# A change to a kernel

A Trainium2 kernel in Tile for eight cores. Each change is traced through the code before it is run; then its result is given, and at the end why.

## The inputs

From the reference program:

~~~python
kernel_name = 'mk_prb_d1_jaxref_r4_74f626'
~~~

The reference program's inputs, by name, type and shape, before any split over the cores:

~~~text
L0_attn_x: bfloat16 [2, 2048, 256]
L0_attn_W_in: bfloat16 [768, 256]
L0_attn_W_out: bfloat16 [256, 256]
L0_ffn_ln_w: bfloat16 [256]
L0_ffn_ln_b: bfloat16 [256]
L0_ffn_router_w: bfloat16 [256, 8]
L0_ffn_gate_w: bfloat16 [8, 256, 512]
L0_ffn_up_w: bfloat16 [8, 256, 512]
L0_ffn_down_w: bfloat16 [8, 512, 256]
L0_ffn_sh_gate: bfloat16 [256, 512]
L0_ffn_sh_up: bfloat16 [256, 512]
L0_ffn_sh_down: bfloat16 [512, 256]
~~~

## The kernel

This version passes the check below.

~~~python
import numpy as np
import ml_dtypes
from concourse import mybir
import concourse.bass as bass
from concourse.libnrt import CoreAddress
from concourse.replica_groups import get_dma_mask_from_physical, logical_to_physical_core_id
BF = mybir.dt.bfloat16
FH = mybir.dt.float16
F32 = mybir.dt.float32
I32 = mybir.dt.int32
U32 = mybir.dt.uint32
AF = mybir.ActivationFunctionType
ALU = mybir.AluOpType
AX = mybir.AxisListType
NT = 4
NE = 8
BS = 64
NOV = 7
NSLOT = (NE + NOV) * BS
R2 = float(np.sqrt(2.0))
def input_shard_spec():
    return {"L0_attn_x": ("core_a", ("core_b", "hbm"), None)}
def _consts():
    j = np.arange(6, dtype=np.float32)
    alpha = (j + 1.0) ** (-1.5)
    tail = np.flip(np.cumsum(np.flip(alpha)))
    b = np.concatenate([np.zeros(1, np.float32), tail[1:].astype(np.float32), np.zeros(5, np.float32)])
    beta = (b / b.sum()).astype(np.float64)[1:6] * np.array([1, 1, 4, 1, 4.0])
    k = np.arange(128)
    ident = np.eye(128)
    strict = (k[:, None] < k[None, :]).astype(np.float64)
    mask = np.ones((128, 256))
    mask[:, :128] = (k[:, None] <= k[None, :])
    sel = np.zeros((128, 4, 65))
    sel[:, 0, [0, 32, 64]] = 1.0 / 256
    sel[:, 1, [0, 32, 64]] = -1.0
    sel[64, 2, 64] = -1.0
    sel[32, 3, 32] = -1.0
    cb = np.concatenate([ident, sel.reshape(128, 260), strict, mask], 1).astype(ml_dtypes.bfloat16)
    rev = np.tile(np.arange(8, 0, -1.0), (128, 1))
    a = np.tile(np.arange(8) * 64.0, (128, 1))
    jthr = np.tile((np.arange(7) + 1) * 64.0, (128, 1))
    jidx = np.tile(np.arange(7) * 1.0, (128, 1))
    one8 = np.ones((128, 8))
    bet = np.tile(np.repeat(beta, 2), (128, 1))
    pcol = k[:, None] + 128.0 * np.arange(8)[None, :]
    bcol = np.zeros((128, 1))
    bcol[:80, 0] = np.repeat(beta, 16)
    betb = np.tile(np.repeat(beta, 16), (128, 1))
    ch = (k[:, None] // 16 == np.arange(8)[None, :]).astype(np.float16)
    neg1 = -np.ones((128, 1))
    cf = np.concatenate([rev, a, jthr, jidx, one8, bet, pcol, bcol, neg1, betb], 1).astype(np.float32)
    msk = np.zeros((8, 128, 8), np.float32)
    for p in range(8):
        for r in range(8):
            if r // 4 == p // 4 and r < p:
                msk[p, :, r] = 1.0
    return cb, ch, cf, msk, beta
def kernel(tc, ins, outs):
    nc = tc.nc
    out = outs[0]
    V, S, G, T = nc.vector, nc.scalar, nc.gpsimd, nc.tensor
    cb_np, ch_np, cf_np, msk_np, beta = _consts()
    cb_d = nc.inline_tensor(cb_np, "cbf")
    ch_d = nc.inline_tensor(ch_np, "cfh")
    cf_d = nc.inline_tensor(cf_np, "cff")
    msk_d = nc.inline_tensor(msk_np, "cmsk")
    groups = [list(range(8))]
    with tc.sbuf_pool(name="sb", bufs=1) as sb, \
         tc.psum_pool(name="pst", bufs=2) as pst, \
         tc.psum_pool(name="psm", bufs=4) as psm, \
         tc.psum_pool(name="psf", bufs=1) as psf, \
         tc.tile_pool(name="dr", bufs=1, space=bass.MemoryType.DRAM) as dr:
        x = sb.tile([128, NT, 256], BF, name="x")
        xin = ins["L0_attn_x"][0].rearrange("(t p) d -> p t d", p=128)
        for h in range(2):
            nc.sync.dma_start(out=x[:, 2 * h:2 * h + 2], in_=xin[:, 2 * h:2 * h + 2])
        ca_ = sb.tile([128, 388], BF, name="ca_")
        nc.scalar.dma_start(out=ca_[:], in_=cb_d[:, 0:388])
        cb = sb.tile([128, 384], BF, name="cb")
        wio = sb.tile([128, 8, 256], BF, name="wio", tag="b4k")
        nc.sync.dma_start(out=wio[:, 0:6], in_=ins["L0_attn_W_in"].rearrange("(c p) d -> p c d", p=128))
        nc.sync.dma_start(out=cb[:], in_=cb_d[:, 388:772])
        rt = sb.tile([128, 2, NE], BF, name="rt")
        lw = sb.tile([128, 2], BF, name="lw")
        lb = sb.tile([128, 2], BF, name="lb")
        nc.sync.dma_start(out=rt[:], in_=ins["L0_ffn_router_w"].rearrange("(k p) e -> p k e", p=128))
        with nc.allow_non_contiguous_dma(reason="two tiny vectors"):
            nc.sync.dma_start(out=lw[:], in_=ins["L0_ffn_ln_w"].rearrange("(k p) -> p k", p=128))
            nc.sync.dma_start(out=lb[:], in_=ins["L0_ffn_ln_b"].rearrange("(k p) -> p k", p=128))
        wbc = sb.tile([128, 256], BF, name="wbc")
        bbc = sb.tile([128, 256], BF, name="bbc")
        nc.sync.dma_start(out=wbc[:], in_=ins["L0_ffn_ln_w"][:].partition_broadcast(128))
        nc.sync.dma_start(out=bbc[:], in_=ins["L0_ffn_ln_b"][:].partition_broadcast(128))
        cf = sb.tile([128, cf_np.shape[1]], F32, name="cf")
        nc.sync.dma_start(out=cf[:], in_=cf_d[:, :])
        ch = sb.tile([128, ch_np.shape[1]], FH, name="ch")
        nc.sync.dma_start(out=ch[:], in_=ch_d[:, :])
        shg = sb.tile([128, 2, 512], BF, name="shg")
        shu = sb.tile([128, 2, 512], BF, name="shu")
        shd = sb.tile([128, 4, 256], BF, name="shd")
        nc.sync.dma_start(out=shg[:], in_=ins["L0_ffn_sh_gate"].rearrange("(k p) f -> p k f", p=128))
        nc.sync.dma_start(out=shu[:], in_=ins["L0_ffn_sh_up"].rearrange("(k p) f -> p k f", p=128))
        nc.sync.dma_start(out=shd[:], in_=ins["L0_ffn_sh_down"].rearrange("(c p) d -> p c d", p=128))
        nc.sync.dma_start(out=wio[:, 6:8], in_=ins["L0_attn_W_out"].rearrange("(c p) d -> p c d", p=128))
        pid = nc.sync.partition_id()
        msk = sb.tile([128, 8], F32, name="msk")
        nc.sync.dma_start(out=msk[:], in_=msk_d[bass.ds(pid, 1)].rearrange("a p r -> (a p) r"))
        W = sb.tile([128, NE, 3072], BF, name="W")
        for e in range(NE):
            nc.sync.dma_start(out=W[:, e, 0:1024].rearrange("p (k f) -> p k f", k=2),
                              in_=ins["L0_ffn_gate_w"][e].rearrange("(k p) f -> p k f", p=128))
            nc.sync.dma_start(out=W[:, e, 1024:2048].rearrange("p (k f) -> p k f", k=2),
                              in_=ins["L0_ffn_up_w"][e].rearrange("(k p) f -> p k f", p=128))
            nc.sync.dma_start(out=W[:, e, 2048:3072].rearrange("p (c d) -> p c d", c=4),
                              in_=ins["L0_ffn_down_w"][e].rearrange("(c p) d -> p c d", p=128))
        ident = ca_[:, 0:128]
        strict = cb[:, 0:128]
        mask = cb[:, 128:384]
        ones = cb[:, 256:384]
        selb = ca_[:, 128:388].rearrange("p (a b) -> p a b", a=4)
        cor = sb.tile([128, 2, 65], FH, name="cor")
        G.tensor_copy(cor[:], selb[:, 2:4])
        identh = sb.tile([128, 128], FH, name="identh")
        identf = sb.tile([128, 128], F32, name="identf")
        iota_ = sb.tile([128, NSLOT], FH, name="iota")
        maskh_ = sb.tile([128, 256], FH, name="maskh")
        iota = iota_[:]
        maskh = maskh_[:]
        onesh = maskh_[:, 128:256]
        o = [0]
        def take(n):
            o[0] += n
            return cf[:, o[0] - n:o[0]]
        rev, cA, jthr, jidx, one8, bet10, pcol, bcol, neg1, betb = [take(n) for n in (8, 8, 7, 7, 8, 10, 8, 1, 1, 80)]
        warm = sb.tile([128, 1], F32, name="warm")
        G.memset(warm[:], 0.0)
        S.activation(warm[:], warm[:], AF.Silu)
        mhalf = sb.tile([128, 2, NT], F32, name="mhalf")
        G.memset(mhalf[:], -0.5)
        Sf = sb.tile([128, NT, 5, 16], F32, name="Sf")
        onesf = sb.tile([128, 1], F32, name="onesf")
        G.memset(onesf[:], 1.0)
        mine = sb.tile([128, 16], F32, name="mine")
        G.memset(mine[:], 0.0)
        F4 = dict(tag="f4", bufs=11)
        wz = sb.tile([128, 512], BF, name="wz", tag="tr")
        V.memset(wz[:], 0.0)
        pf = [psf.tile([128, 2, 256], F32, name=f"pf{i}") for i in range(2)]
        scr = [a[:].rearrange("p a b -> p (a b)") for a in pf]
        def dummy(n):
            for i in range(n):
                T.matmul(scr[1], lhsT=wz[:, 0:128], rhs=wz[:], start=True, stop=True)
        ms = tc.manual_schedule(engines={mybir.EngineType.PE, mybir.EngineType.Pool, mybir.EngineType.DVE, mybir.EngineType.Activation})
        ms.__enter__()
        dummy(6)
        st = sb.tile([128, NT, 6], F32, name="st")
        mv = sb.tile([128, NT, 2], F32, name="mv")
        for t in range(NT):
            V.bn_stats(st[:, t, :], x[:, t, :])
        for t in range(NT):
            V.bn_aggr(mv[:, t, :], st[:, t, :])
        mean = mv[:, :, 0]
        var = mv[:, :, 1]
        v2 = sb.tile([128, 2, NT], F32, name="v2")
        xT = sb.tile([128, 2, 512], BF, name="xT")
        ps = pst.tile([128, 2, 512], BF, name="tp")
        for k in range(2):
            for t in range(NT):
                T.transpose(ps[:, k, t * 128:(t + 1) * 128], x[:, t, k * 128:(k + 1) * 128], ident)
        V.tensor_scalar(v2[:, 0, :], var, 1e-5, None, op0=ALU.add)
        V.tensor_copy(xT[:, 0, :], ps[:, 0, :])
        V.scalar_tensor_tensor(v2[:, 1, :], v2[:, 0, :], 1e-5, var, op0=ALU.mult, op1=ALU.add)
        V.tensor_copy(xT[:, 1, :], ps[:, 1, :])
        rs = sb.tile([128, 2, NT], F32, name="rs")
        G.tensor_tensor(rs[:, 1], v2[:, 1], mhalf[:, 1], op=ALU.pow)
        G.tensor_tensor(rs[:, 0], v2[:, 0], mhalf[:, 0], op=ALU.pow)
        rs4 = sb.tile([128, NT], F32, name="rs4")
        G.tensor_scalar(rs4[:], rs[:, 0], 0.25, None, op0=ALU.mult)
        G.iota(iota, [[1, NSLOT]], base=0, channel_multiplier=0, allow_small_or_imprecise_dtypes=True)
        G.tensor_copy(identf[:], ident)
        G.tensor_copy(identh[:], ident)
        G.tensor_copy(maskh, mask)
        WT = sb.tile([128, 2, 1024], BF, name="WT")
        for k in range(2):
            ps = pst.tile([128, 768], BF, name="tp")
            for c in (2, 3, 4, 5, 0, 1):
                T.transpose(ps[:, c * 128:(c + 1) * 128], wio[:, c, k * 128:(k + 1) * 128], ident)
            if k == 0:
                S.copy(WT[:, k, 0:768], ps[:])
            else:
                V.tensor_copy(WT[:, k, 0:768], ps[:])
        mr = sb.tile([65, 512], FH, name="mr")
        mh = sb.tile([65, 512], FH, name="mh")
        sr = sb.tile([65, 768], FH, name="sr")
        sh_ = sb.tile([65, 768], FH, name="sh_")
        pm = scr[0][0:65, :]
        def rowsum(o_, i, rhs, last):
            for k in range(2):
                T.matmul(o_, lhsT=selb[:, i], rhs=rhs(k), start=(k == 0), stop=(last and k == 1))
        rowsum(pm, 0, lambda k: xT[:, k, :], True)
        pm2_ = psm.tile([128, 512], F32, name="mm")
        pm2 = pm2_[0:65, :]
        rowsum(pm2, 0, lambda k: xT[:, k, :], False)
        S.copy(mh[:], pm)
        HI, LO = 1.0 - 1e-6, -1.0 + 1e-6
        TK = [sb.tile([128, 1024], F32, name=f"TK{p}", **F4) for p in range(5)]
        vv = sb.tile([128, NT, 256], BF, name="vv")
        wr = sb.tile([128, 2, 2, NE], F32, name="wr")
        whl = sb.tile([128, 2, 2, 2, NE], BF, name="whl")
        V.tensor_tensor(wr[:, :, 0], rt[:], lw[:].unsqueeze(2).to_broadcast([128, 2, NE]), op=ALU.mult)
        V.tensor_tensor(wr[:, :, 1], rt[:], lb[:].unsqueeze(2).to_broadcast([128, 2, NE]), op=ALU.mult)
        nf = sb.tile([128, NT, 256], BF, name="nf", tag="nf")
        def z1(t):
            V.tensor_scalar(nf[:, t, :], x[:, t, :], mv[:, t, 0:1], rs[:, 1, t:t + 1], op0=ALU.subtract, op1=ALU.mult)
        V.tensor_copy(whl[:, :, 0], wr[:])
        z1(0)
        V.tensor_tensor(whl[:, :, 1], wr[:], whl[:, :, 0], op=ALU.subtract)
        for t in (1, 2, 3):
            z1(t)
        pkv = []
        def main(t):
            ps = psm.tile([128, 512], F32, name="mm")
            pkv.append(ps)
            for k in range(2):
                T.matmul(ps[:], lhsT=xT[:, k, t * 128:(t + 1) * 128], rhs=WT[:, k, 256:768], start=(k == 0), stop=False)
        def rank3(t):
            ps = pkv[t]
            T.matmul(ps[:], lhsT=mr[:, t * 128:(t + 1) * 128], rhs=sr[:, 256:768], start=False, stop=True)
            S.activation(TK[0][:, t * 256:(t + 1) * 256], ps[:, 0:256], AF.Copy, scale=rs4[:, t:t + 1])
            S.activation(vv[:, t, :], ps[:, 256:512], AF.Copy, scale=rs[:, 0, t:t + 1])
        pw_ = scr[1][0:65, :]
        rowsum(pw_, 1, lambda k: WT[:, k, 256:768], True)
        pr = psm.tile([128, 6, 2, NE], F32, name="mm")
        for t in range(NT):
            for k in range(2):
                T.matmul(pr[:, t], lhsT=xT[:, k, t * 128:(t + 1) * 128], rhs=whl[:, k, :, 0], start=(k == 0), stop=(k == 1))
        for k in range(2):
            T.matmul(pr[:, 4:6], lhsT=ones, rhs=whl[:, k], start=(k == 0), stop=(k == 1))
        S.copy(sh_[:, 256:768], pw_)
        T.matmul(pm2, lhsT=cor[0:65, 0], rhs=mh[:], start=False, stop=True)
        S.copy(mr[:], pm2)
        rowsum(pm, 1, lambda k: WT[:, k, 256:768], False)
        T.matmul(pm, lhsT=cor[0:65, 1], rhs=sh_[:, 256:768], start=False, stop=True)
        S.copy(sr[:, 256:768], pm)
        main(0)
        main(1)
        s1c0 = sb.tile([128, 2, NE], F32, name="s1c0")
        lg = sb.tile([128, NT, NE], F32, name="lg")
        B3 = [128, NT, NE]
        mx = sb.tile([128, NT], F32, name="mx")
        sc = sb.tile([128, NT], F32, name="sc")
        eq = sb.tile([128, NT, NE], F32, name="eq")
        m2 = sb.tile([128, NT], F32, name="m2")
        oh = sb.tile([128, NT, NE], BF, name="oh")
        def nmul(w_, op, a, b):
            V.tensor_tensor(nf[:, a:b], nf[:, a:b], w_[:].unsqueeze(1).to_broadcast([128, b - a, 256]), op=op)
        V.tensor_copy(s1c0[:], pr[:, 4])
        nmul(wbc, ALU.mult, 0, 1)
        V.tensor_tensor(s1c0[:], pr[:, 5], s1c0[:], op=ALU.add)
        nmul(bbc, ALU.add, 0, 1)
        V.tensor_tensor(lg[:], mean.unsqueeze(2).to_broadcast(B3), s1c0[:, 0:1, :].to_broadcast(B3), op=ALU.mult)
        nmul(wbc, ALU.mult, 1, 2)
        V.tensor_tensor(lg[:], pr[:, 0:4, 0, :], lg[:], op=ALU.subtract)
        nmul(bbc, ALU.add, 1, 2)
        V.tensor_tensor(lg[:], pr[:, 0:4, 1, :], lg[:], op=ALU.add)
        nmul(wbc, ALU.mult, 2, 3)
        V.tensor_tensor(lg[:], lg[:], rs[:, 1, :].unsqueeze(2).to_broadcast(B3), op=ALU.mult)
        nmul(bbc, ALU.add, 2, 3)
        V.tensor_tensor(lg[:], lg[:], s1c0[:, 1:2, :].to_broadcast(B3), op=ALU.add)
        nmul(wbc, ALU.mult, 3, 4)
        V.tensor_reduce(mx[:], lg[:], axis=AX.X, op=ALU.max)
        nmul(bbc, ALU.add, 3, 4)
        V.tensor_tensor(eq[:], lg[:], mx[:].unsqueeze(2).to_broadcast(B3), op=ALU.is_equal)
        ra = sb.tile([128, 2, NT], F32, name="ra")
        V.scalar_tensor_tensor(ra[:, 0], mean, -1.0, rs[:, 0], op0=ALU.mult, op1=ALU.mult)
        V.tensor_tensor(eq[:], eq[:], rev.unsqueeze(1).to_broadcast(B3), op=ALU.mult)
        V.tensor_scalar(ra[:, 1], rs[:, 0], 1.0, None, op0=ALU.add)
        V.tensor_reduce(m2[:], eq[:], axis=AX.X, op=ALU.max)
        V.tensor_tensor(oh[:], rev.unsqueeze(1).to_broadcast(B3), m2[:].unsqueeze(2).to_broadcast(B3), op=ALU.is_equal)
        nfT = sb.tile([128, 2, 512], BF, name="nfT")
        rank3(0)
        main(2)
        rank3(1)
        ps = pst.tile([128, 2, 512], BF, name="tp")
        for k in range(2):
            for t in range(NT):
                T.transpose(ps[:, k, t * 128:(t + 1) * 128], nf[:, t, k * 128:(k + 1) * 128], ident)
        V.tensor_copy(nfT[:].rearrange("p k s -> p (k s)"), ps[:].rearrange("p k s -> p (k s)"))
        rank3(2)
        S.activation(sc[:], mx[:], AF.Tanh, scale=0.5)
        V.tensor_scalar(sc[:], sc[:], 0.5, 0.5, op0=ALU.mult, op1=ALU.add)
        main(3)
        rank3(3)
        pk = pst.tile([128, NT + 1, NE], F32, name="tp")
        for t in range(NT):
            T.matmul(pk[:, NT, :], lhsT=ones, rhs=oh[:, t, :], start=(t == 0), stop=(t == NT - 1))
        for t in range(NT):
            for t2 in range(t):
                T.matmul(pk[:, t, :], lhsT=ones, rhs=oh[:, t2, :], start=(t2 == 0), stop=False)
            T.matmul(pk[:, t, :], lhsT=strict, rhs=oh[:, t, :], start=(t == 0), stop=True)
        B7 = [128, NE, NOV]
        B78 = [128, NOV, NE]
        g7 = sb.tile([128, NE, NOV], F32, name="g7")
        g8 = sb.tile([128, NOV, NE], F32, name="g8")
        ob = sb.tile([128, NE], F32, name="ob")
        cum = sb.tile([128, NE], F32, name="cum")
        bv = sb.tile([128, NE], F32, name="bv")
        ab = sb.tile([128, NE], F32, name="ab")
        sl = sb.tile([128, NT, NE], F32, name="sl")
        slf = sb.tile([128, NT], F32, name="slf")
        slh = sb.tile([128, NT], FH, name="slh")
        slb = sb.tile([128, 512], FH, name="slb")
        eb = sb.tile([128, NOV], F32, name="eb")
        ebi = sb.tile([128, NOV], I32, name="ebi")
        ebi2 = sb.tile([128, NOV], I32, name="ebi2")
        V.tensor_scalar(TK[0][:], TK[0][:], HI, LO, op0=ALU.min, op1=ALU.max)
        V.tensor_tensor(g7[:], pk[:, NT, :].unsqueeze(2).to_broadcast(B7), jthr.unsqueeze(1).to_broadcast(B7), op=ALU.is_gt)
        V.tensor_reduce(ob[:], g7[:], axis=AX.X, op=ALU.add)
        V.tensor_tensor_scan(cum[:], one8, ob[:], 0.0, op0=ALU.mult, op1=ALU.add)
        V.tensor_tensor(bv[:], cum[:], ob[:], op=ALU.subtract)
        V.tensor_tensor(g8[:], cum[:].unsqueeze(1).to_broadcast(B78), jidx.unsqueeze(2).to_broadcast(B78), op=ALU.is_le)
        V.tensor_scalar(bv[:], bv[:], 64.0, 448.0, op0=ALU.mult, op1=ALU.add)
        V.tensor_reduce(eb[:], g8[:], axis=AX.X, op=ALU.add)
        V.tensor_tensor(ab[:], cA, bv[:], op=ALU.subtract)
        V.tensor_scalar(ebi[:], eb[:], 7.0, None, op0=ALU.min)
        V.scalar_tensor_tensor(sl[:], pk[:, 0:NT, :], 64.0, ab[:].unsqueeze(1).to_broadcast(B3), op0=ALU.is_lt, op1=ALU.mult)
        V.tensor_tensor(sl[:], pk[:, 0:NT, :], sl[:], op=ALU.add)
        sq = [sb.tile([128, 1024], F32, name=n_, **F4) for n_ in ("sqk", "w4k", "ddk")]
        hs = sb.tile([128, 4, 512], BF, name="hs", **F4)
        sg4 = []
        def shared(c):
            pg = psm.tile([128, 512], F32, name="mm")
            for k in range(2):
                T.matmul(pg[:], lhsT=shg[:, k, c * 128:(c + 1) * 128], rhs=nfT[:, k, :], start=(k == 0), stop=(k == 1))
            pu = psm.tile([128, 512], F32, name="mm")
            for k in range(2):
                T.matmul(pu[:], lhsT=shu[:, k, c * 128:(c + 1) * 128], rhs=nfT[:, k, :], start=(k == 0), stop=(k == 1))
            sg = sb.tile([128, 512], BF, name="sg", tag="sg", bufs=2)
            S.activation(sg[:], pg[:], AF.Silu)
            sg4.append((pu, sg))
        def hsm(c):
            pu, sg = sg4[c]
            V.tensor_tensor(hs[:, c, :], pu[:], sg[:], op=ALU.mult)
        P = sb.tile([128, NT, NSLOT], BF, name="P", tag="P8")
        def perm(t):
            V.tensor_scalar(P[:, t, :], iota, slf[:, t:t + 1], sc[:, t:t + 1], op0=ALU.is_equal, op1=ALU.mult)
        shared(0)
        shared(1)
        S.activation(sq[0][:], TK[0][:], AF.Square, scale=R2)
        hsm(0)
        V.tensor_tensor(sl[:], sl[:], bv[:].unsqueeze(1).to_broadcast(B3), op=ALU.add)
        hsm(1)
        V.tensor_tensor(sl[:], sl[:], oh[:], op=ALU.mult)
        shared(2)
        shared(3)
        V.tensor_scalar(TK[1][:], sq[0][:], -1.0, None, op0=ALU.add)
        V.tensor_reduce(slf[:], sl[:], axis=AX.X, op=ALU.add)
        V.tensor_copy(slh[:], slf[:])
        hsm(2)
        perm(0)
        perm(1)
        hsm(3)
        perm(2)
        perm(3)
        ps = pst.tile([128, 2, 256], BF, name="tp")
        for k in range(2):
            for c in range(2):
                T.transpose(ps[:, k, c * 128:(c + 1) * 128], wio[:, 6 + c, k * 128:(k + 1) * 128], ident)
        S.copy(WT[:, :, 768:1024], ps[:])
        TV = sb.tile([128, 5, NT, 256], BF, name="TV")
        vflat = vv[:].rearrange("p t c -> p (t c)")
        tr = sb.tile([128, 64, 8], F32, name="tr", tag="tr")
        def tv(eng, p):
            eng.tensor_tensor(TV[:, p].rearrange("p t c -> p (t c)"), TK[p][:], vflat, op=ALU.mult)
        def hsumP(p):
            k4 = TK[p][:].rearrange("p (a d) -> p a d", d=16)
            G.tensor_tensor(tr[:], k4[:, :, 0:8], k4[:, :, 8:16], op=ALU.add)
            G.tensor_tensor(tr[:, :, 0:4], tr[:, :, 0:4], tr[:, :, 4:8], op=ALU.add)
            G.tensor_tensor(tr[:, :, 0:2], tr[:, :, 0:2], tr[:, :, 2:4], op=ALU.add)
            t4 = tr[:].rearrange("p (a h) d -> p a h d", h=16)
            G.tensor_tensor(Sf[:, :, p, :], t4[:, :, :, 0], t4[:, :, :, 1], op=ALU.add)
        def hsumV(p):
            V.tensor_reduce(Sf[:, :, p, :], TK[p][:].rearrange("p (a h d) -> p a h d", h=16, d=16), axis=AX.X, op=ALU.add)
        allt = sb.tile([128, 8, 16], F32, name="allt")
        exch = tc.collective(replica_groups=groups, shared_outs=[allt[:]], sems=1)
        cc = exch.__enter__()
        tv(G, 0)
        hsumP(0)
        tv(G, 1)
        hsumP(1)
        def f4(n_, dt=F32):
            return sb.tile([128, 1024], dt, name=n_, **F4)
        TQ = [f4("TQ0"), f4("TQ1"), None, None, None]
        sqq = [f4("sqq"), f4("w4q"), None]
        TQ[2] = f4("TQ2")
        sqq[2] = f4("ddq")
        TQ[3] = f4("TQ3")
        TQ[4] = f4("TQ4")
        TL = [f4(f"TL{p}", FH) for p in range(5)]
        TH = [sb.tile([128, 1024], FH, name=f"TH{p}", tag="th", bufs=5) for p in range(5)]
        pq_ = scr[1][0:65, 0:256]
        rowsum(pq_, 1, lambda k: WT[:, k, 0:256], True)
        pq2 = scr[0][0:65, 0:256]
        rowsum(pq2, 1, lambda k: WT[:, k, 0:256], False)
        S.copy(sh_[:, 0:256], pq_)
        prs = psm.tile([128, 512], F32, name="mm")
        for t in range(NT):
            T.matmul(prs[:, t * 128:(t + 1) * 128], lhsT=rs4[:, t:t + 1].to_broadcast([128, 128]), rhs=identf, start=True, stop=True)
        rbc = sb.tile([128, 512], F32, name="rbc")
        S.copy(rbc[:], prs[:])
        T.matmul(pq2, lhsT=cor[0:65, 1], rhs=sh_[:, 0:256], start=False, stop=True)
        S.copy(sr[:, 0:256], pq2)
        pqs = []
        for h in range(2):
            ps = psm.tile([128, 512], F32, name="mm")
            pqs.append(ps)
            hsl = slice(h * 128, (h + 1) * 128)
            for k in range(2):
                T.matmul(ps[:], lhsT=WT[:, k, hsl], rhs=xT[:, k, :], start=(k == 0), stop=False)
        V.scalar_tensor_tensor(TK[2][:], TK[1][:], -0.5, TK[0][:], op0=ALU.add, op1=ALU.mult)
        for h in range(2):
            hsl = slice(h * 128, (h + 1) * 128)
            T.matmul(pqs[h][:], lhsT=sr[:, hsl], rhs=mr[:], start=False, stop=True)
            V.tensor_tensor(TQ[0][:, h * 512:(h + 1) * 512], pqs[h][:], rbc[:], op=ALU.mult)
        S.activation(sq[1][:], TK[1][:], AF.Square, scale=R2)
        S.activation(TK[3][:], sq[1][:], AF.Identity, bias=neg1, scale=1.0)
        tv(G, 2)
        tv(G, 3)
        V.scalar_tensor_tensor(sq[2][:], sq[1][:], -0.5, TK[1][:], op0=ALU.add, op1=ALU.subtract)
        V.tensor_scalar(TQ[0][:], TQ[0][:], HI, LO, op0=ALU.min, op1=ALU.max)
        V.tensor_tensor(TK[4][:], sq[2][:], TK[0][:], op=ALU.mult)
        tv(V, 4)
        xsT = sb.tile([128, 2, NSLOT], BF, name="xsT")
        for c0, c1 in ((0, 512), (512, NSLOT)):
            for k in range(2):
                ps = psm.tile([128, c1 - c0], F32, name="mm")
                for t in range(NT):
                    T.matmul(ps[:], lhsT=nf[:, t, k * 128:(k + 1) * 128], rhs=P[:, t, c0:c1], start=(t == 0), stop=(t == NT - 1))
                S.copy(xsT[:, k, c0:c1], ps[:])
        psl = pst.tile([128, 512], F32, name="tp")
        for t in range(NT):
            T.matmul(psl[:, t * 128:(t + 1) * 128], lhsT=slh[:, t:t + 1].to_broadcast([128, 128]), rhs=identh[:], start=True, stop=True)
        S.copy(slb[:], psl[:])
        for t in range(NT):
            for c in range(4):
                T.matmul(pf[t // 2][:, t % 2, :], lhsT=hs[:, c, t * 128:(t + 1) * 128], rhs=shd[:, c, :], start=(c == 0 and t % 2 == 0), stop=False)
        def wov(j):
            w_ = sb.tile([128, 3072], BF, name="wov", tag="wov", bufs=3)[:] if j < 3 else W[:, j - 3, :]
            er = nc.sync.value_load((ebi if j < 3 else ebi2)[0:1, j:j + 1], min_val=0, max_val=7)
            nc.sync.dma_start(out=w_[:, 0:1024].rearrange("p (k f) -> p k f", k=2),
                              in_=ins["L0_ffn_gate_w"][bass.ds(er, 1)].rearrange("a (k p) f -> p (a k) f", p=128))
            nc.sync.dma_start(out=w_[:, 1024:2048].rearrange("p (k f) -> p k f", k=2),
                              in_=ins["L0_ffn_up_w"][bass.ds(er, 1)].rearrange("a (k p) f -> p (a k) f", p=128))
            nc.sync.dma_start(out=w_[:, 2048:3072].rearrange("p (c d) -> p c d", c=4),
                              in_=ins["L0_ffn_down_w"][bass.ds(er, 1)].rearrange("a (c p) d -> p (a c) d", p=128))
            return w_
        wo_ = [wov(j) for j in range(3)]
        def wgt(b, o_, n_):
            if b < NE:
                return W[:, b, o_:o_ + n_]
            return wo_[b - NE][:, o_:o_ + n_]
        def gu(i):
            blks = [2 * i, 2 * i + 1] if i < 7 else [14]
            nb = len(blks)
            pg = psm.tile([128, 2, 4, BS], F32, name="mm")
            pu = psm.tile([128, 2, 4, BS], F32, name="mm")
            for pp, off in ((pg, 0), (pu, 1024)):
                for j, b in enumerate(blks):
                    for c in range(4):
                        for k in range(2):
                            T.matmul(pp[:, j, c, :], lhsT=wgt(b, off + k * 512 + c * 128, 128), rhs=xsT[:, k, b * BS:(b + 1) * BS], start=(k == 0), stop=(k == 1))
            sg = sb.tile([128, 2, 4, BS], BF, name="sgr", tag="sg", bufs=2)
            hb = sb.tile([128, 2, 4, BS], BF, name="hb", bufs=2)
            S.activation(sg[:, 0:nb], pg[:, 0:nb], AF.Silu)
            V.tensor_tensor(hb[:, 0:nb], pu[:, 0:nb], sg[:, 0:nb], op=ALU.mult)
            return i, blks, hb
        ysl = []
        PT = sb.tile([128, 8, 512], BF, name="PT", tag="P8")
        def mkpt(*ii):
            for i in ii:
                V.tensor_scalar(PT[:, i, :], slb[:], pcol[:, i:i + 1], None, op0=ALU.is_equal)
        def comb(i):
            n_ = 128 if i < 7 else 64
            for t in range(NT):
                T.matmul(pf[t // 2][:, t % 2, :], lhsT=PT[0:n_, i, t * 128:(t + 1) * 128], rhs=ysl[i][0:n_, :], start=False, stop=False)
        def down(a):
            i, blks, hb = a
            nb = len(blks)
            py = psm.tile([128, 256], F32, name="mm")
            for c in range(4):
                for j, b in enumerate(blks):
                    T.matmul(py[j * 64:(j + 1) * 64, :], lhsT=hb[:, j, c, :], rhs=wgt(b, 2048 + c * 256, 256), start=(c == 0), stop=(c == 3))
            ys = sb.tile([128, 256], BF, name="ys", bufs=5)
            S.copy(ys[0:64 * nb, :], py[0:64 * nb, :])
            ysl.append(ys)
        base = sb.tile([128, NT, 256], F32, name="base", tag="b4k")
        def bas(t):
            S.activation(base[:, t, :], x[:, t, :], AF.Identity, scale=ra[:, 1, t:t + 1], bias=ra[:, 0, t:t + 1])
        SH = sb.tile([128, NT, 80], FH, name="SH")
        SL = sb.tile([128, NT, 80], FH, name="SL")
        Sb = sb.tile([128, NT, 80], F32, name="Sb")
        hsumV(2)
        hsumP(3)
        b0 = gu(0)
        hsumV(4)
        bas(0)
        bas(1)
        S.activation(sqq[0][:], TQ[0][:], AF.Square, scale=R2)
        b1 = gu(1)
        down(b0)
        S.copy(TH[0][:], TQ[0][:])
        G.tensor_tensor(Sb[:], Sf[:].rearrange("p t a b -> p t (a b)"), betb.unsqueeze(1).to_broadcast([128, NT, 80]), op=ALU.mult)
        G.tensor_copy(SH[:], Sb[:])
        G.tensor_tensor(SL[:], Sb[:], SH[:], op=ALU.subtract)
        V.tensor_copy(ebi2[:], ebi[:])
        b2 = gu(2)
        down(b1)
        bas(2)
        bas(3)
        V.tensor_scalar(TQ[1][:], sqq[0][:], -1.0, None, op0=ALU.add)
        S.activation(sqq[1][:], TQ[1][:], AF.Square, scale=R2)
        carB = sb.tile([128, 16], F32, name="carB")
        tot = psm.tile([128, 32], F32, name="mm")
        for c0, t0 in ((0, 0), (16, 2)):
            for p in range(5):
                for h in range(2):
                    j = c0 + p * 2 + h
                    for t in (0, 1):
                        T.matmul(tot[:, j:j + 1], lhsT=TV[:, p, t0 + t, h * 128:(h + 1) * 128], rhs=ones[:, 0:1], start=(t == 0), stop=(t == 1))
        for t in range(NT):
            T.matmul(tot[0:80, 26:27], lhsT=Sf[:, t].rearrange("p a b -> p (a b)"), rhs=onesf[:], start=(t == 0), stop=(t == NT - 1))
        totA = sb.tile([128, 10], F32, name="totA")
        V.tensor_copy(totA[:], tot[:, 0:10])
        V.tensor_tensor(mine[:, 0:10], tot[:, 16:26], totA[:], op=ALU.add)
        V.tensor_copy(mine[0:80, 10:11], tot[0:80, 26:27])
        V.tensor_tensor(carB[:, 0:10], totA[:], bet10, op=ALU.mult)
        (recv,) = cc.sems
        inc = cc.remote_dma_broadcast_einops(allt[:], mine[:], remote_sem=recv, repeat="R p f -> S p R f")
        cc.wait_inc(recv, inc, acquire=[allt[:]])
        exch.__exit__(None, None, None)
        wo_ += [wov(j) for j in range(3, 7)]
        V.scalar_tensor_tensor(TQ[2][:], TQ[1][:], -0.5, TQ[0][:], op0=ALU.add, op1=ALU.mult)
        b3 = gu(3)
        S.copy(TH[1][:], TQ[1][:])
        G.tensor_tensor(TL[0][:], TQ[0][:], TH[0][:], op=ALU.subtract)
        G.tensor_tensor(TL[1][:], TQ[1][:], TH[1][:], op=ALU.subtract)
        V.scalar_tensor_tensor(sqq[2][:], sqq[1][:], -0.5, TQ[1][:], op0=ALU.add, op1=ALU.subtract)
        down(b2)
        ksc = sb.tile([128, NT, 80], F32, name="ksc", **F4)
        psk = pst.tile([128, NT, 80], F32, name="tp")
        for s_ in (SH, SL):
            T.matmul(psk[:], lhsT=maskh[:, 0:128], rhs=s_[:], start=(s_ is SH), stop=False)
            for t in range(NT - 1):
                T.matmul(psk[:, t + 1:NT, :], lhsT=onesh, rhs=s_[:, t:t + 1, :].to_broadcast([128, NT - 1 - t, 80]), start=False, stop=False)
        cm = sb.tile([128, 16, 8], F32, name="cm")
        V.tensor_tensor(cm[:], allt[:].rearrange("p r f -> p f r"), msk[:].unsqueeze(1).to_broadcast([128, 16, 8]), op=ALU.mult)
        car = sb.tile([128, 16], F32, name="car")
        V.tensor_reduce(car[:], cm[:], axis=AX.X, op=ALU.add)
        V.tensor_tensor(car[:, 0:10], car[:, 0:10], bet10, op=ALU.mult)
        V.tensor_tensor(carB[:, 0:10], carB[:, 0:10], car[:, 0:10], op=ALU.add)
        V.tensor_tensor(car[:, 10:11], car[:, 10:11], bcol, op=ALU.mult)
        cdh = sb.tile([128, 1], FH, name="cdh")
        cdl = sb.tile([128, 1], FH, name="cdl")
        V.tensor_copy(cdh[:], car[:, 10:11])
        V.tensor_tensor(cdl[:], car[:, 10:11], cdh[:], op=ALU.subtract)
        b4 = gu(4)
        S.copy(TH[2][:], TQ[2][:])
        G.tensor_tensor(TL[2][:], TQ[2][:], TH[2][:], op=ALU.subtract)
        S.activation(TQ[3][:], sqq[1][:], AF.Identity, bias=neg1, scale=1.0)
        down(b3)
        for c_ in (cdh, cdl):
            T.matmul(psk[:], lhsT=c_[0:80, :].to_broadcast([80, 128]), rhs=identh[0:80, 0:80].unsqueeze(1).to_broadcast([80, NT, 80]), start=False, stop=(c_ is cdl))
        psq = pst.tile([128, NT, 5, 16], F32, name="tp")
        def qsum(p):
            for t in range(NT):
                for h in range(2):
                    for Tq in (TH, TL):
                        T.matmul(psq[:, t, p, h * 8:h * 8 + 8], lhsT=Tq[p][:, h * 512 + t * 128:h * 512 + t * 128 + 128], rhs=ch[:], start=(Tq is TH), stop=(Tq is TL))
        accs = [None, None]
        pend, pacc, bprod = [], [], []
        def accB(a, b):
            if a == 0:
                accs[1] = psm.tile([128, 2, 256], F32, name="mm")
            for p in range(a, b):
                T.matmul(accs[1][:], lhsT=ident, rhs=bprod[p][:], start=(p == 0), stop=(p == 4))
        def numer(p, hf):
            t0 = 2 * hf
            ca = carB if hf else car
            pc = psm.tile([128, 2, 256], F32, name="mm")
            for h in range(2):
                hsl = slice(h * 128, (h + 1) * 128)
                T.matmul(pc[:, h, :], lhsT=TV[:, p, t0, hsl], rhs=mask[:, 0:256], start=True, stop=False)
                T.matmul(pc[:, h, 128:256], lhsT=TV[:, p, t0 + 1, hsl], rhs=mask[:, 0:128], start=False, stop=True)
            cs = sb.tile([128, 2, 256], BF, name="cs", bufs=3)
            for h in range(2):
                j = p * 2 + h
                S.activation(cs[:, h, :], pc[:, h, :], AF.Identity, bias=ca[:, j:j + 1], scale=float(beta[p]))
            pend.append((p, hf, cs))
            if len(pend) > 1:
                flush()
        def addup():
            while pacc:
                hf, pr_ = pacc.pop(0)
                na = sb.tile([128, 2, 256], BF, name="acc", bufs=2)
                V.tensor_tensor(na[:], accs[hf][:], pr_[:], op=ALU.add)
                accs[hf] = na
        def flush():
            p, hf, cs = pend.pop(0)
            pr_ = sb.tile([128, 2, 256], BF, name="prod", bufs=4)
            (G if hf and p < 4 else V).tensor_tensor(pr_[:], TH[p][:].rearrange("p (h s) -> p h s", h=2)[:, :, hf * 256:hf * 256 + 256], cs[:], op=ALU.mult)
            addup()
            if hf:
                bprod.append(pr_)
            elif p == 0:
                accs[hf] = pr_
            else:
                pacc.append((hf, pr_))
        def prb(hf):
            pb = pst.tile([128, 2, 256], F32, name="tp")
            for h in range(2):
                for t in range(2):
                    T.matmul(pb[:, h, t * 128:(t + 1) * 128], lhsT=rdx[:, 2 * hf + t, h * 8:(h + 1) * 8, :].rearrange("p a b -> p (a b)"), rhs=ident, start=True, stop=True)
            return pb
        def norm(hf, pb):
            oT = sb.tile([128, 2, 256], BF, name="oT", bufs=2)
            V.tensor_tensor(oT[:], accs[hf][:], pb[:], op=ALU.mult)
            return oT
        def proj(hf, oT, dst):
            for t in range(2):
                for h in range(2):
                    T.matmul(pf[hf][:, t, :], lhsT=oT[:, h, t * 128:(t + 1) * 128], rhs=WT[:, h, 768:1024], start=False, stop=(h == 1 and t == 1))
            for t in range(2):
                V.tensor_tensor(dst[:, 2 * hf + t, :], pf[hf][:, t, :], base[:, 2 * hf + t, :], op=ALU.add)
        numer(0, 0)
        V.tensor_tensor(TQ[4][:], sqq[2][:], TQ[0][:], op=ALU.mult)
        V.tensor_copy(TH[3][:], TQ[3][:])
        G.tensor_tensor(TL[3][:], TQ[3][:], TH[3][:], op=ALU.subtract)
        b5 = gu(5)
        numer(1, 0)
        down(b4)
        V.tensor_copy(TH[4][:], TQ[4][:])
        G.tensor_tensor(TL[4][:], TQ[4][:], TH[4][:], op=ALU.subtract)
        S.copy(ksc[:], psk[:])
        numer(2, 0)
        mkpt(0, 1)
        qsum(0)
        numer(3, 0)
        down(b5)
        qsum(1)
        comb(0)
        mkpt(2, 3)
        numer(4, 0)
        comb(1)
        b6 = gu(6)
        comb(2)
        numer(0, 1)
        qsum(2)
        mkpt(4, 5)
        comb(3)
        down(b6)
        numer(1, 1)
        mkpt(6, 7)
        qsum(3)
        b7 = gu(7)
        comb(4)
        comb(5)
        qsum(4)
        dpr = sb.tile([128, NT, 5, 16], F32, name="dpr", **F4)
        rd = sb.tile([128, NT, 16], F32, name="rd")
        V.tensor_tensor(dpr[:], psq[:], ksc[:].rearrange("p t (a b) -> p t a b", a=5), op=ALU.mult)
        V.tensor_reduce(rd[:], dpr[:].rearrange("p t a b -> p t b a"), axis=AX.X, op=ALU.add)
        V.tensor_scalar(rd[:], rd[:], 1e-7, None, op0=ALU.add)
        V.reciprocal(rd[:], rd[:])
        rdx = sb.tile([128, NT, 16, 16], BF, name="rdx", **F4)
        V.tensor_copy(rdx[:], rd[:].unsqueeze(3).to_broadcast([128, NT, 16, 16]))
        down(b7)
        comb(6)
        numer(2, 1)
        pbA = prb(0)
        oTA = norm(0, pbA)
        pbB = prb(1)
        rdB = sb.tile([128, 2, 256], BF, name="rdB", tag="rbc")
        fin = sb.tile([128, NT, 256], BF, name="fin", tag="nf")
        comb(7)
        proj(0, oTA, fin)
        numer(3, 1)
        S.copy(rdB[:], pbB[:])
        accB(0, 2)
        numer(4, 1)
        accB(2, 4)
        flush()
        accB(4, 5)
        oTB = norm(1, rdB)
        proj(1, oTB, fin)
        every = [sb.tile([128, 8, 256], BF, name=f"every{t}", **F4) for t in range(NT)]
        ov = out.rearrange("b s d -> (b s) d").rearrange("(r t p) d -> t p r d", r=8, p=128)
        with tc.collective(replica_groups=groups, shared_outs=[e_[:] for e_ in every], sems=NT) as cc:
            for arm in tc.SwitchCoreId([mybir.EngineType.Pool, mybir.EngineType.SP], n=128):
                rank = arm.logical % 8
                phys = [logical_to_physical_core_id(arm.logical - rank + r, arm.node_id_4) for r in range(8)]
                masks = [get_dma_mask_from_physical(phys[r], phys[0]) for r in range(8)]
                root = CoreAddress.from_physical(phys[0])
                if rank == 0:
                    cc.wait_entry_barrier(synchronizes=[])
                for t in range(NT):
                    if rank == 0:
                        cc.wait_inc(cc.sems[t], sum(m.bit_count() for m in masks[1:]), acquire=[every[t][:]])
                        nc.sync.dma_start(out=ov[t][:, 0], in_=fin[:, t])
                        nc.sync.dma_start(out=ov[t][:, 1:8], in_=every[t][:, 1:8])
                    else:
                        cc.remote_dma(every[t][:, rank], fin[:, t], remote_sem=cc.sems[t], pid=root.pnc, routing_id=root.rid,
                                      dma_engine_mask=masks[rank])
        ms.__exit__(None, None, None)
~~~

## The check

Each version is built for the chip and then run in the instruction-level simulator with its race detector on. The run must end, and the outputs must be finite and agree with the reference within bounds. A version can fail by a data race, a semaphore race, a deadlock, NaN or inf, wrong values, a read of memory that it has not written, or a refusal by the build. The simulator fills memory that was never written with NaN and refuses most reads of bytes that still belong to an earlier tile. Tile gives a tile its slot at its first write; tiles of one tag take their slots in the order in which the code first writes them, while other ready work may be reordered; a deadlock over slots is found when the kernel is built. The race detector takes semaphore waits and drains, with what follows from them, as order. Queue order serves between TensorE's matmuls and transposes, except in the row-tile case below; on another engine it does not order a compute instruction's write after an earlier compute instruction's read, whatever the distance. It also counts as data races, when nothing orders them, two engines on one PSUM bank and 32-partition quadrant, reads included; two matmuls from different row tiles of one tiling mode into one bank and quadrant; and two Pool instructions in which different Q7 cores both read or both write the same 16 partitions, the cores being counted from each operand's start partition. A wait on an engine's compute instruction covers its earlier compute instructions. Most reads of SBUF or PSUM bytes last written under another tensor's name are refused, padding included.

## Change 1, to the kernel above

~~~diff
--- before.py
+++ after.py
@@ -480,9 +480,9 @@
         def mkpt(*ii):
             for i in ii:
                 V.tensor_scalar(PT[:, i, :], slb[:], pcol[:, i:i + 1], None, op0=ALU.is_equal)
-        def comb(i):
+        def comb(i, ts=range(NT)):
             n_ = 128 if i < 7 else 64
-            for t in range(NT):
+            for t in ts:
                 T.matmul(pf[t // 2][:, t % 2, :], lhsT=PT[0:n_, i, t * 128:(t + 1) * 128], rhs=ysl[i][0:n_, :], start=False, stop=False)
         def down(a):
             i, blks, hb = a
@@ -513,13 +513,6 @@
         G.tensor_tensor(Sb[:], Sf[:].rearrange("p t a b -> p t (a b)"), betb.unsqueeze(1).to_broadcast([128, NT, 80]), op=ALU.mult)
         G.tensor_copy(SH[:], Sb[:])
         G.tensor_tensor(SL[:], Sb[:], SH[:], op=ALU.subtract)
-        V.tensor_copy(ebi2[:], ebi[:])
-        b2 = gu(2)
-        down(b1)
-        bas(2)
-        bas(3)
-        V.tensor_scalar(TQ[1][:], sqq[0][:], -1.0, None, op0=ALU.add)
-        S.activation(sqq[1][:], TQ[1][:], AF.Square, scale=R2)
         carB = sb.tile([128, 16], F32, name="carB")
         tot = psm.tile([128, 32], F32, name="mm")
         for c0, t0 in ((0, 0), (16, 2)):
@@ -535,11 +528,18 @@
         V.tensor_tensor(mine[:, 0:10], tot[:, 16:26], totA[:], op=ALU.add)
         V.tensor_copy(mine[0:80, 10:11], tot[0:80, 26:27])
         V.tensor_tensor(carB[:, 0:10], totA[:], bet10, op=ALU.mult)
+        V.tensor_copy(ebi2[:], ebi[:])
         (recv,) = cc.sems
         inc = cc.remote_dma_broadcast_einops(allt[:], mine[:], remote_sem=recv, repeat="R p f -> S p R f")
         cc.wait_inc(recv, inc, acquire=[allt[:]])
         exch.__exit__(None, None, None)
+        b2 = gu(2)
+        down(b1)
         wo_ += [wov(j) for j in range(3, 7)]
+        bas(2)
+        bas(3)
+        V.tensor_scalar(TQ[1][:], sqq[0][:], -1.0, None, op0=ALU.add)
+        S.activation(sqq[1][:], TQ[1][:], AF.Square, scale=R2)
         V.scalar_tensor_tensor(TQ[2][:], TQ[1][:], -0.5, TQ[0][:], op0=ALU.add, op1=ALU.mult)
         b3 = gu(3)
         S.copy(TH[1][:], TQ[1][:])
@@ -569,8 +569,6 @@
         G.tensor_tensor(TL[2][:], TQ[2][:], TH[2][:], op=ALU.subtract)
         S.activation(TQ[3][:], sqq[1][:], AF.Identity, bias=neg1, scale=1.0)
         down(b3)
-        for c_ in (cdh, cdl):
-            T.matmul(psk[:], lhsT=c_[0:80, :].to_broadcast([80, 128]), rhs=identh[0:80, 0:80].unsqueeze(1).to_broadcast([80, NT, 80]), start=False, stop=(c_ is cdl))
         psq = pst.tile([128, NT, 5, 16], F32, name="tp")
         def qsum(p):
             for t in range(NT):
@@ -608,7 +606,7 @@
         def flush():
             p, hf, cs = pend.pop(0)
             pr_ = sb.tile([128, 2, 256], BF, name="prod", bufs=4)
-            (G if hf and p < 4 else V).tensor_tensor(pr_[:], TH[p][:].rearrange("p (h s) -> p h s", h=2)[:, :, hf * 256:hf * 256 + 256], cs[:], op=ALU.mult)
+            (G if hf and p < 3 else V).tensor_tensor(pr_[:], TH[p][:].rearrange("p (h s) -> p h s", h=2)[:, :, hf * 256:hf * 256 + 256], cs[:], op=ALU.mult)
             addup()
             if hf:
                 bprod.append(pr_)
@@ -641,6 +639,8 @@
         down(b4)
         V.tensor_copy(TH[4][:], TQ[4][:])
         G.tensor_tensor(TL[4][:], TQ[4][:], TH[4][:], op=ALU.subtract)
+        for c_ in (cdh, cdl):
+            T.matmul(psk[:], lhsT=c_[0:80, :].to_broadcast([80, 128]), rhs=identh[0:80, 0:80].unsqueeze(1).to_broadcast([80, NT, 80]), start=False, stop=(c_ is cdl))
         S.copy(ksc[:], psk[:])
         numer(2, 0)
         mkpt(0, 1)
@@ -648,23 +648,12 @@
         numer(3, 0)
         down(b5)
         qsum(1)
-        comb(0)
+        numer(4, 0)
         mkpt(2, 3)
-        numer(4, 0)
-        comb(1)
+        qsum(2)
         b6 = gu(6)
-        comb(2)
         numer(0, 1)
-        qsum(2)
-        mkpt(4, 5)
-        comb(3)
-        down(b6)
-        numer(1, 1)
-        mkpt(6, 7)
         qsum(3)
-        b7 = gu(7)
-        comb(4)
-        comb(5)
         qsum(4)
         dpr = sb.tile([128, NT, 5, 16], F32, name="dpr", **F4)
         rd = sb.tile([128, NT, 16], F32, name="rd")
@@ -674,23 +663,31 @@
         V.reciprocal(rd[:], rd[:])
         rdx = sb.tile([128, NT, 16, 16], BF, name="rdx", **F4)
         V.tensor_copy(rdx[:], rd[:].unsqueeze(3).to_broadcast([128, NT, 16, 16]))
+        numer(1, 1)
+        down(b6)
+        comb(0)
+        comb(1)
+        b7 = gu(7)
+        numer(2, 1)
+        mkpt(4, 5, 6, 7)
+        comb(2)
+        comb(3)
         down(b7)
-        comb(6)
-        numer(2, 1)
+        numer(3, 1)
         pbA = prb(0)
         oTA = norm(0, pbA)
         pbB = prb(1)
         rdB = sb.tile([128, 2, 256], BF, name="rdB", tag="rbc")
         fin = sb.tile([128, NT, 256], BF, name="fin", tag="nf")
-        comb(7)
+        numer(4, 1)
+        S.copy(rdB[:], pbB[:])
+        for i in range(4, 8):
+            comb(i, (0, 1))
         proj(0, oTA, fin)
-        numer(3, 1)
-        S.copy(rdB[:], pbB[:])
-        accB(0, 2)
-        numer(4, 1)
-        accB(2, 4)
         flush()
-        accB(4, 5)
+        for i in range(4, 8):
+            comb(i, (2, 3))
+        accB(0, 5)
         oTB = norm(1, rdB)
         proj(1, oTB, fin)
         every = [sb.tile([128, 8, 256], BF, name=f"every{t}", **F4) for t in range(NT)]
~~~

### Trace

1. Hunks in order.
   - `comb` gains `ts`, a subset of the `t` loop. It touches `pf`, `PT` and `ysl`.
   - `ebi2`, `gu(2)`, `down(b1)`, `bas(2)`, `bas(3)`, `TQ[1]` and `sqq[1]` leave their place before `tot`. `ebi2` goes before the exchange, and the rest after `exch.__exit__`.
   - `wov(3..6)` now follows `gu(2)` and `down(b1)`.
   - The `cdh`/`cdl` matmuls into `psk` move down to just before `S.copy(ksc[:], psk[:])`.
   - `flush` gives Pool the second-half products with `p < 3`, no longer `p < 4`.
   - The tail is reordered: `comb(0)` now follows `down(b6)`, `numer(4,0)`, `gu(6)`, `numer(0,1)` and `numer(1,1)`. `mkpt(4..7)` is late, `comb(4..7)` is split by half, and `accB` becomes one call of five.
   - Tags involved: `mm` (psm, 4), `tp` (pst, 2), `ys` (5), `prod` (4), `cs` (3), `hb` and `sg` (2).

2. Does the late `wov(3..6)` overwrite weights still in use? `W[:, j - 3, :]` with j = 3..6 writes blocks 0..3. Their readers are `gu(0)`, `gu(1)`, `down(b0)` and `down(b1)`. All of these now stand before the `wov` line, so Tile adds the write-after-read waits. `gu(2)` and `down(b2)` read blocks 4 and 5, which are untouched. `ebi2` is copied from `ebi` before the register load reads it. This closes.

3. Is `psk` complete when it is copied? `SH` and `SL` open the group with `start=True` on the first matmul. The `cdh`/`cdl` matmuls use `start=False` and still precede `S.copy(ksc[:], psk[:])`. `psq` is the other `tp` slot and is first written by `qsum(0)`, after the copy in code order. Its `start=True` matmuls clear bits in `psq`'s own bank only; the Trainium skill's PSUM page limits that clear to one bank and the written quadrants. `pbA` later needs the slot that the `ksc` copy frees, and `pbB` the one that `dpr` frees. Both copies come earlier. This closes.

4. Does `prod` overrun with `accB(0, 5)` at the end? `bprod` collects five tiles, and the ring has 4. The fifth is written by the last `flush()` on VectorE and waits for `bprod[0]`. Its reader is the `p=0` matmul of `accB`. Ahead of it on TensorE stand `comb(4..7, (2, 3))` and earlier work, none of which needs the fifth product. The `p=4` matmul alone waits for it. By itself this ring moves forward.

5. Is `accs[0]` finished before `norm(0, pbA)`? `addup()` runs before the append, so product (4,0), flushed inside `numer(0, 1)`, is added at the flush inside `numer(1, 1)`. `norm(0, pbA)` follows `numer(3, 1)`. The sum has all five terms.

6. Now the `ys` ring: `ys = sb.tile([128, 256], BF, name="ys", bufs=5)`, written by `S.copy(ys[0:64 * nb, :], py[0:64 * nb, :])` and read only by `comb`. Calls in new order: `down(b0)` after `gu(1)`, `down(b1)` after `gu(2)`, `down(b2)` after `gu(3)`, `down(b3)` after `gu(4)`, `down(b4)` after `numer(1, 0)`. These fill five slots. `down(b5)` after `numer(3, 0)` is the sixth, so its `S.copy` must wait until `comb(0)` has read `ysl[0]`.

7. Was the same wait harmless before? The old order was `down(b5)`, `qsum(1)`, `comb(0)`. `qsum(1)` writes `psq`, a `tp` tile, and reads `TH[1]` and `TL[1]`, produced earlier. `PT[0]` comes from `mkpt(0, 1)`, issued before. TensorE reached `comb(0)` without anything ScalarE issues after the `ys` copy, so the wait ended.

8. What stands between them now? On TensorE after the `py` matmuls of `down(b5)`: `qsum(1)`, `numer(4, 0)`, `qsum(2)`, `gu(6)`, `numer(0, 1)`, `qsum(3)`, `qsum(4)`, `numer(1, 1)`, `down(b6)`, then `comb(0)`. TensorE and Activation are both listed in `tc.manual_schedule(engines=...)`, so each keeps code order. The question is whether TensorE gets through the `mm` allocations without ScalarE.

9. Count the four `mm` slots from `down(b5)` on, with ScalarE held at the sixth `ys` copy.
   - `py` of b5: its reader is the held `S.copy`, so it stays occupied.
   - `pc` of `numer(4, 0)`: its readers are `S.activation(cs[:, h, :], pc[:, h, :], ...)`, queued behind the held copy. Occupied.
   - `pg` of `gu(6)`: its reader is the Silu on ScalarE, behind the held copy. Occupied.
   - `pu` of `gu(6)`: its reader is `V.tensor_tensor(hb[:, 0:nb], pu[:, 0:nb], sg[:, 0:nb], ...)`, which needs `sg` from that Silu. Occupied.

   All four slots are held. The next `mm` tile is `pc` of `numer(0, 1)`, and its first matmul cannot get a slot.

10. Is there another way to free a slot? Older `mm` tiles (`pc` of `numer(3, 0)` and before) are read by ScalarE work ahead of the held copy, or by VectorE work that needs nothing past it, so they do drain. That still leaves four slots for five tiles. `comb(0)` is the only reader of `ysl[0]`, and with the default `ts=range(NT)` all four of its matmuls come after `numer(0, 1)` and `numer(1, 1)` on TensorE. The cycle is: the `ys` copy on ScalarE waits for `comb(0)`; `comb(0)` waits in TensorE order behind `numer(0, 1)`; `numer(0, 1)` waits for an `mm` slot; every `mm` slot waits for ScalarE past the `ys` copy.

11. Remaining places, briefly. `down(b6)` and `down(b7)` need `comb(1)` and `comb(2)` in the same way, but come later than the cycle. The split `comb` covers `t` 0,1 before `proj(0)` and 2,3 before `proj(1)`, so its sums are complete. The `p=3` product moved to VectorE reads SBUF operands only and is legal there.

12. Weighing: no data, operand or semaphore fault appeared in steps 2 to 5. Steps 6 to 10 give a slot cycle fixed by code order on two in-order engines, independent of timing. A deadlock over slots is found while the kernel is built, so it is met before anything runs. The forecast is a deadlock between the `ys` ring and the `mm` ring.

Verdict before the run: it deadlocks (chance of passing: 3 in 100).

### Result

The version deadlocked.

~~~text
concourse.bass_interp.DeadlockException: Deadlock detected!
Tile ys_1122 (needed by I-1123, InstTensorCopy from kernel.py::495) is waiting for a slot of tag 'ys' (without tag= or offset=, a tile's tag is its name) of pool 'sb' (bufs=5); all of that tag's slots are held by ys_1066, ys_709, ys_816, ys_922, ys_995.
Tile mm_1208 (needed by I-1209, InstMatmult from kernel.py::591) is waiting for a slot of tag 'mm' (without tag= or offset=, a tile's tag is its name) of pool 'psm' (bufs=4); all of that tag's slots are held by mm_1113, mm_1140, mm_1170, mm_1171.
If the tiles on a line above must be live at the same time, raise bufs= for their tag or give some of them another tag.
Core 0, ins I-1146, InstActivation from kernel.py::596 deadlocked waiting for instruction I-1123, InstTensorCopy from kernel.py::495 to start in instruction I-1146
Core 0, ins I-1147, InstActivation from kernel.py::596 deadlocked waiting for instruction I-1146, InstActivation from kernel.py::596 to start in instruction I-1147
Core 0, ins I-1206, InstActivation from kernel.py::475 deadlocked waiting for instruction I-1147, InstActivation from kernel.py::596 to start in instruction I-1206
Core 0, ins I-1207, InstTensorTensor from kernel.py::476 deadlocked waiting for instruction I-1206, InstActivation from kernel.py::475 to complete in instruction I-1207
Core 0, ins I-1210, InstMatmult from kernel.py::592 deadlocked waiting for instruction I-1209, InstMatmult from kernel.py::591 to start in instruction I-1210
Core 0, ins I-1211, InstMatmult from kernel.py::591 deadlocked waiting for instruction I-1209, InstMatmult from kernel.py::591 to start in instruction I-1211
Core 0, ins I-1211, InstMatmult from kernel.py::591 deadlocked waiting for instruction I-1210, InstMatmult from kernel.py::592 to start in instruction I-1211
Core 0, ins I-1212, InstMatmult from kernel.py::592 deadlocked waiting for instruction I-1209, InstMatmult from kernel.py::591 to start in instruction I-1212
[cut]
~~~

## Trying a fix

Steps 6 to 10 found it. `ys_1122`, needed by I-1123, is the sixth `ys` tile, of `down(b5)`; `mm_1208`, needed by I-1209, is the `pc` of `numer(0, 1)`. Moving `comb(0)` behind that numerator closed the cycle. Restoring it after `qsum(1)` needs no extra buffer.

~~~diff
--- before.py
+++ after.py
@@ -649,4 +649,5 @@
         down(b5)
         qsum(1)
+        comb(0)
         numer(4, 0)
         mkpt(2, 3)
@@ -666,5 +667,4 @@
         numer(1, 1)
         down(b6)
-        comb(0)
         comb(1)
         b7 = gu(7)
~~~

Only `qsum(1)` stands between `down(b5)` and `comb(0)`, and it needs no later ScalarE work, so the sixth copy can run. The seventh waits for `comb(1)`, directly after `down(b6)`; the eighth waits for `comb(2)`, before `down(b7)`. `PT[0]` is ready from `mkpt(0, 1)`, and `pf` has no reader yet. The fifth `prod` of the second half waits only for the first `accB` matmul. No space is added; a hidden fault in the reordered tail remains the main risk. Chance of passing: 87 in 100.

The patched version passed the check.

The run confirms that the slot cycle is gone and no other fault shows in the simulator; the patched version was not run on a chip. The patch cures the fault for the check and gives up only the late place of `comb(0)`. A sixth `ys` slot could keep that place, its space untested. "`pf` has no reader yet" is false: `S.copy(mh[:], pm)` reads `pf[0]` through `scr`, before the accumulation.

## Why change 1 failed

The rule is the check's own: a tile gets its slot at its first write, tiles of one tag in code order, and a slot cycle is found at build. The manual schedule lists TensorE and ScalarE, so neither engine can reorder around the wait. Before the change, `comb(0)` released the first `ys` slot before TensorE asked for any further `mm` tile after the `py` of `down(b5)`.

On a chip. The build stops while the instructions are being ordered, so no program exists and nothing reaches a chip.

The trace in hindsight. The forecast was right, and steps 6, 9 and 10 decided it. Step 3 holds, though its wording is loose: "the one that `dpr` frees" is the slot of `psq`, which the `dpr` multiply reads last, and that multiply is not a copy. Step 4's `prod` ring and the split `comb` of step 11 stay in the patched version, which passed, so those doubts are settled for the simulator.

To carry over. When a slot's last reader is moved later under a manual schedule, count the first writes of that tag before the reader, then count the other rings' tiles that the reader's engine must allocate on the way while the blocked engine stands still.
